# A change to a kernel

A Trainium2 kernel in raw Bass. Each change is traced through the code before it is run; then its result is given, and at the end why.

## The inputs

From the reference program:

~~~python
kernel_name = 'mk_adaln_d2_jaxref_r8_52d71f'
~~~

The reference program's inputs, by name, type and shape:

~~~text
L0_attn_x: float32 [4, 512, 256]
L0_attn_wq: float32 [256, 256]
L0_attn_bq: float32 [256]
L0_attn_wk: float32 [256, 64]
L0_attn_bk: float32 [64]
L0_attn_wv: float32 [256, 64]
L0_attn_bv: float32 [64]
L0_attn_wo: float32 [256, 256]
L0_attn_bo: float32 [256]
L0_attn_q_norm_scale: float32 [16]
L0_attn_k_norm_scale: float32 [16]
L0_ffn_weight: float32 [256, 256]
L0_ffn_scale_weight: float32 [256]
L0_ffn_bias: float32 [256]
L0_c: float32 [4, 256]
L0_wmod: float32 [256, 1536]
L1_attn_slope_rate: float32 [16, 1, 1]
L1_attn_w_qkv: float32 [6144, 256]
L1_attn_w_gate: float32 [2048, 256]
L1_attn_w_out: float32 [256, 2048]
L1_attn_norm_w: float32 [2048]
L1_ffn_gate_w: float32 [8, 256]
L1_ffn_w1: float32 [8, 256, 352]
L1_ffn_w2: float32 [8, 176, 256]
L1_ffn_sw1: float32 [176, 256]
L1_ffn_sw2: float32 [176, 256]
L1_ffn_sw3: float32 [256, 176]
L1_c: float32 [4, 256]
L1_wmod: float32 [256, 1536]
~~~

## The kernel

This version passes the check below. Parts that the changes do not touch are left out, as marked.

~~~python
from contextlib import ExitStack
import numpy as np
import concourse.bass as bass
from concourse import mybir
F32 = mybir.dt.float32
F32R = mybir.dt.float32r
F16 = mybir.dt.float16
BF16 = mybir.dt.bfloat16
U32 = mybir.dt.uint32
I32 = mybir.dt.int32
ALU = mybir.AluOpType
ACT = mybir.ActivationFunctionType
AX = mybir.AxisListType
P = 128
# ... lines 15 to 28 left out
PAIRS = H1 // 2
UNITS = 2 * B
E, I = 8, 176
FE = E * I
FA = FE + I
FT = -(-FA // P)
TE = FE // P
WF = 2 * KT * P + D
IH = I // 2
WX = KT * 2 * I + 2 * D
# ... lines 39 to 43 left out
class Names:
    def __init__(self, nc, ctx, stage):
        self.nc, self.ctx, self.stage = nc, ctx, stage
    def sb(self, name, shape, dt):
        return self.ctx.enter_context(self.nc.sbuf_tensor(f"{self.stage}_{name}", shape, dt))
    def psum(self):
        return self.ctx.enter_context(self.nc.psum_tensor(f"{self.stage}_psum", [P, 8, 512], F32))
    def sem(self, name):
        return self.nc.alloc_semaphore(f"{self.stage}_{name}")
    def sems(self, name, n):
        return [self.sem(f"{name}{k}") for k in range(n)]
def at(i, size=1):
    return slice(i, i + size) if isinstance(i, int) else bass.ds(i, size)
# ... lines 57 to 69 left out
def front_order():
# ... lines 71 to 89 left out
    order = ([("L stats", 0), ("L rstd", 0)] + decays(0, 5) + [("mod", 0), ("mod copy", 0), ("L norm", 0), ("cast",),
             ("xt", 0)] + decays(5, 7) + [("pj", 0, 0)] + decays(7, 8) + [("pj", 0, 1), ("mod", 1), ("sq", 0), ("std", 0),
             ("rms", 0), ("krot", 0), ("kt", 0), ("rp", 0), ("qt", 0, 0), ("mod", 2), ("mod copy", 1), ("va", 0),
             ("rp", 1), ("mod copy", 2)] + scores(0)[:2] + [("rp", 2)] + scores(0)[2:] + [("mod", 3)] + decays(8, 10)
             + [("mod copy", 3)])
# ... lines 95 to 166 left out
class Carried:
    def __init__(self, t):
        half = t["yacc"][:, 0:2, :].rearrange("p t n -> p (t n)").bitcast(F16)
        self.wo = half[:, 0:KT * D].rearrange("p (k n) -> p k n", k=KT)
        self.bias, self.ones_row = half[:, KT * D:KT * D + D], half[:, KT * D + D:KT * D + D + P]
# ... lines 172 to 175 left out
class LastPost:
# ... lines 177 to 202 left out
    def scalar_aot(self, nc, act):
        act.wait_ge(self.ao_turned, 1)
        nc.scalar.copy(self.left.aot, self.ps[:, self.bank, :].bitcast(F16)[:, 0:KT * S].rearrange("p (k n) -> p k n", k=KT)
# ... lines 206 to 276 left out
    def scalar_ht(self, nc, act, i):
# ... lines 278 to 289 left out
        nc.scalar.copy(self.t["h_parts"][:, 0, :, b * S:], self.ht[:, :, :]).then_inc(self.high_done, 1)
    def lower(self, eng, engine, i):
        hp, cols = self.t["h_parts"], slice((B - 1) * S, B * S)
        eng.wait_ge(self.high_done, i + 1)
        engine.tensor_tensor(hp[:, 1, :, cols], self.ht[:, :, :], hp[:, 0, :, cols].bitcast(F32), ALU.subtract
# ... lines 295 to 304 left out
def front_stage(nc, t, d):
# ... lines 306 to 318 left out
    with ExitStack() as ctx:
# ... lines 320 to 360 left out
        wraw = t["wraw"][:, :].rearrange("p (k n) -> p k n", k=KT)
# ... lines 362 to 377 left out
        decays = ([t["wraw"][:, i * S:(i + 1) * S] for i in range(4)]
                  + [t["yacc"][:, TB + 2 * i:TB + 2 * i + 2, :].rearrange("p t n -> p (t n)") for i in range(6)])
        slot_full = n.sems("slot_full", SLOTS)
        cond_loaded, slope_loaded, x_loaded = n.sem("cond_loaded"), n.sem("slope_loaded"), n.sems("x_loaded", B)
        wmod_loaded, wqkv_loaded, wo_loaded = n.sems("wmod_loaded", 4), n.sem("wqkv_loaded"), n.sem("wo_loaded")
        bias_loaded, tables_loaded, ffn_loaded = n.sem("bias_loaded"), n.sem("tables_loaded"), n.sem("ffn_loaded")
        next_loaded, kt_loaded, stored = n.sem("next_loaded"), n.sems("kt_loaded", G0), n.sem("stored")
# ... lines 385 to 395 left out
        w_scaled, w_high, w_ready = n.sem("w_scaled"), n.sem("w_high"), n.sem("w_ready")
# ... lines 397 to 417 left out
        def filled(eng, ev):
            m = place[ev]
            eng.wait_ge(slot_full[m % SLOTS], m // SLOTS + 1)
        def emptied(eng, ev):
            eng.wait_ge(freed[ev[0]], number[ev])
        MODS = ((0, (0, 1)), (0, (2, 3, 4, 5)), (1, (0, 1, 2)), (1, (3, 4, 5)))
# ... lines 424 to 428 left out
        with nc.Block() as block:
            @block.sync
            def _(sp):
# ... lines 432 to 469 left out
                sp.dma_start(t["wraw"][:, :].rearrange("p (k n) -> p k n", k=KT), d["w1p"][0]).then_inc(next_loaded, 16)
# ... lines 471 to 474 left out
            def _(pe):
                for ev in order:
# ... lines 477 to 482 left out
                    if kind == "mod":
                        l, parts = MODS[ev[1]]
# ... lines 485 to 489 left out
                        for i, c in enumerate(parts):
# ... lines 491 to 496 left out
                    elif kind == "gb":
                        pe.wait_ge(ones_ready, 1)
                        pe.wait_ge(diag_ready, ev[1] + 1)
                        for half in range(2):
                            for part in range(2):
                                last = nc.tensor.matmul(out[:, half, :], ones[:, :], diag[:, part, half, :],
# ... lines 503 to 614 left out
            def _(act):
# ... lines 616 to 619 left out
                for ev in order:
# ... lines 621 to 627 left out
                    elif kind == "cast":
                        act.wait_ge(wqkv_loaded, 16)
                        nc.scalar.copy(wqkv[:, :, :], wqkv32).then_inc(wqkv_cast, 1)
                        act.wait_ge(bias_loaded, 16)
                        act.wait_ge(bias_zeroed, 1)
                        nc.scalar.copy(bias[0:1, :], bias32).then_inc(bias_cast, 1)
                    elif kind == "gb":
# ... lines 635 to 639 left out
                        nc.scalar.copy(t["gate"][:, ev[1]].rearrange("p (c b) n -> p c (b n)", c=2), banks(ev)
                                       ).then_inc(gates_copied, 1)
                        if ev[1] == 0:
                            act.wait_ge(ones_set, 1)
                            act.wait_ge(wo_loaded, 16)
                            nc.scalar.copy(wo[:, :, :], wo32).then_inc(wo_cast, 1)
                    elif kind == "w0":
                        act.wait_ge(next_loaded, 16)
                        nc.scalar.copy(w0[:, 0], wraw[:, :, 0:2 * P]).then_inc(w0_high, 1)
                    elif kind == "w ffn":
                        act.wait_ge(w_scaled, 1)
                        nc.scalar.copy(wp[:, 0], wffn).then_inc(w_high, 1)
                    elif kind == "diag" and ev[1] == 0:
                        act.wait_ge(ones_set, 1)
                        nc.scalar.copy(ones[:, :], ones32[:, :]).then_inc(ones_ready, 1)
# ... lines 655 to 668 left out
                    elif kind == "pj":
# ... lines 670 to 676 left out
                        nc.scalar.copy(qkv[:, 2 * i:2 * i + 2, :], banks(ev)[:, :, 0:QKV0]).then_inc(qkv_done, 1)
# ... lines 678 to 686 left out
                    elif kind == "kt":
# ... lines 688 to 692 left out
                        nc.scalar.copy(kall[:, b % 2, :], banks16(ev)[:, 0:S]).then_inc(kt_done, 1)
                    elif kind == "qt":
                        filled(act, ev)
                        nc.scalar.copy(qt[:, ev[2], :], banks16(ev)[:, 0:S]).then_inc(qt_done, 1)
                    elif kind == "q2":
                        filled(act, ev)
                        nc.scalar.copy(qt2[:, ev[1] % G0, :], banks16(ev)[:, 0:S]).then_inc(qt2_done, 1)
# ... lines 700 to 706 left out
                    elif kind == "at":
# ... lines 708 to 711 left out
                        nc.scalar.copy(aot[:, :, :], banks16(ev)[:, 0:KT * S].rearrange("p (k n) -> p k n", k=KT)
                                       ).then_inc(aot_done, 1)
                    elif kind == "ta":
# ... lines 715 to 721 left out
                        nc.scalar.copy(hp[:, 0, :, b * S:(b + 1) * S], ht[:, :, :]).then_inc(a_high, 1)
                    elif kind == "tb":
# ... lines 724 to 730 left out
                        nc.scalar.copy(hp[:, 0, :, b * S:(b + 1) * S], ht[:, :, :]).then_inc(b_high, 1)
            @block.vector
            def _(dve):
# ... lines 734 to 762 left out
                def columns(l):
# ... lines 764 to 776 left out
                    nc.vector.tensor_tensor(gpart[:, 1, 2 * l:2 * l + 2], gb, gpart[:, 0, 2 * l:2 * l + 2].bitcast(F32),
                                            ALU.subtract).then_inc(gate_parts, 1)
                for ev in order:
                    kind = ev[0]
                    if kind == "mod copy":
                        l, parts = MODS[ev[1]]
                        ev = ("mod", ev[1])
                        filled(dve, ev)
                        nc.vector.tensor_copy(t["mod"][:, l, parts[0]:parts[-1] + 1].rearrange("p c k b -> p (c k b)"),
                                              banks(ev)[:, 0, 0:len(parts) * KT * B]).then_inc(mod_copied, 1)
                        dve.wait_ge(mod_copied, ev[1] + 1)
                        for c in parts:
# ... lines 789 to 793 left out
                    elif kind == "w0":
                        dve.wait_ge(w0_high, 1)
                        nc.vector.tensor_tensor(w0[:, 1], wraw[:, :, 0:2 * P], w0[:, 0].bitcast(F32), ALU.subtract
                                                ).then_inc(w0_ready, 1)
                    elif kind == "w ffn":
# ... lines 799 to 801 left out
                        dve.wait_ge(w_high, 1)
                        nc.vector.tensor_tensor(wp[:, 1], wffn, wp[:, 0].bitcast(F32), ALU.subtract).then_inc(w_ready, 1)
# ... lines 804 to 843 left out
                    elif ev == ("krot", 0):
# ... lines 845 to 853 left out
                        nc.vector.tensor_tensor(own[:, :, :, 0:hd], rc_[:, :, H0:NH, 0:hd], rs_[:, :, H0:NH, hd:D0],
                                                ALU.subtract).then_inc(k_roped, 1)
                        nc.vector.tensor_tensor(own[:, :, :, hd:D0], rc_[:, :, H0:NH, hd:D0], rs_[:, :, H0:NH, 0:hd],
                                                ALU.add).then_inc(k_roped, 1)
                    elif kind == "rp":
# ... lines 859 to 869 left out
                        nc.vector.tensor_tensor(q[:, :, :, 0:hd], rc_[:, :, heads, 0:hd], rs_[:, :, heads, hd:D0], ALU.subtract)
# ... lines 871 to 880 left out
                    elif kind == "rope":
# ... lines 882 to 887 left out
                        nc.vector.tensor_tensor(q[:, :, :, 0:hd], rc_[:, :, 0:H0, 0:hd], rs_[:, :, 0:H0, hd:D0], ALU.subtract)
# ... lines 889 to 933 left out
                    elif kind in ("A low", "B low"):
# ... lines 935 to 938 left out
                        nc.vector.tensor_tensor(hp[:, 1, :, cols], ht[:, :, :], hp[:, 0, :, cols].bitcast(F32),
                                                ALU.subtract).then_inc(low, 1)
            @block.gpsimd
            def _(pool):
# ... lines 943 to 974 left out
                for ev in order:
# ... lines 976 to 1021 left out
                    elif kind == "krot" and ev[1]:
# ... lines 1023 to 1032 left out
                        nc.gpsimd.tensor_tensor(own[:, :, :, 0:hd], rc_[:, :, H0:NH, 0:hd], rs_[:, :, H0:NH, hd:D0],
                                                ALU.subtract).then_inc(k_roped, 1)
# ... lines 1035 to 1068 left out
def expert_raw(t):
    return t["wraw"][:, 0:2 * WF].rearrange("p (i n) -> p i n", i=2)
class LateNorm:
# ... lines 1072 to 1127 left out
    def vector_norm(self, nc, dve, n, b):
        dve.wait_ge(self.rstd_done, n + 1)
        for tt in range(TB):
            last = nc.vector.tensor_scalar(self.t["yacc"][:, b * TB + tt, :], self.t["x"][:, b * TB + tt, :],
                                           self.mv[:, tt, 0:1], self.rstd[:, tt:tt + 1], ALU.subtract, ALU.mult)
# ... lines 1133 to 1145 left out
    def scalar_high(self, nc, act, n, b):
        act.wait_ge(self.ht_done, n * KT + KT)
        nc.scalar.copy(self.t["h_parts"][:, 0, :, b * S:(b + 1) * S], self.ht[:, :, :]).then_inc(self.high_done, 1)
    def vector_low(self, nc, dve, n, b):
# ... lines 1150 to 1152 left out
        nc.vector.tensor_tensor(hp[:, 1, :, cols], self.ht[:, :, :], hp[:, 0, :, cols].bitcast(F32),
                                ALU.subtract).then_inc(self.low_done, 1)
# ... lines 1155 to 1162 left out
def attention1_stage(nc, t, d):
# ... lines 1164 to 1175 left out
    with ExitStack() as ctx:
        n = Names(nc, ctx, "attn1")
        wraw = t["wraw"][:, :].rearrange("p (k n) -> p k n", k=KT)
# ... lines 1179 to 1204 left out
        ring_full = n.sems("ring_full", RING)
        w_loaded, wo_loaded, mask_loaded = n.sem("w_loaded"), n.sem("wo_loaded"), n.sems("mask_loaded", 2)
        w_hi, w_ready = n.sems("w_hi", 3), n.sems("w_ready", 3)
        norm_loaded, norm_halved = n.sem("norm_loaded"), n.sem("norm_halved")
        wo_scaled, wo_hi, wo_ready = n.sem("wo_scaled"), n.sem("wo_hi"), n.sem("wo_ready")
        q_silu, q_hi, q_ready = n.sem("q_silu"), n.sem("q_hi"), n.sem("q_ready")
        k_silu, k_hi, k_ready = n.sem("k_silu"), n.sem("k_hi"), n.sem("k_ready")
        v_silu, v_hi, v_ready = n.sem("v_silu"), n.sem("v_hi"), n.sem("v_ready")
        gate_done = n.sem("gate_done")
        p_masked, p_hi, p_ready = n.sem("p_masked"), n.sem("p_hi"), n.sem("p_ready")
        o_full, gated, y_hi, y_ready = n.sem("o_full"), n.sem("gated"), n.sem("y_hi"), n.sem("y_ready")
        squared, summed = n.sem("squared"), n.sem("summed")
# ... lines 1217 to 1222 stand in the diff
            m = place[task]
            if task in first_tasks:
                return
            i = ring_tasks.index(task) - RING
            missing = 1 if isinstance(it, int) and it == PAIRS - 1 and i >= 0 and ring_tasks[i] in unmade else 0
            made_before = 1 if m % RING < AHEAD else 0
            eng.wait_ge(ring_full[m % RING], it * turns + (m // RING + 1 - missing - made_before))
        def emptied(eng, task, it):
            kind, u = task[0], task[1]
            if kind == "s":
                eng.wait_ge(p_masked, it * (UNITS * NB) + (u * NB + task[2] + 1))
            elif kind == "v":
                eng.wait_ge(v_silu, it * (2 * B) + (u + task[2] + 1))
            elif kind == "g":
                eng.wait_ge(gate_done, it * UNITS + (u + 1))
            else:
                eng.wait_ge({"q": q_silu, "k": k_silu}[kind], it * UNITS + (u + 2))
# ... lines 1240 to 1245 stand in the diff
            body(0, True, False)
            with eng.Fori(1, PAIRS - 1) as it:
                body(it, False, False)
            body(PAIRS - 1, False, True)
        with nc.Block() as block:
            @block.sync
            def _(sp):
                sp.dma_start(normw[:, :], d["norm_w"]).then_inc(norm_loaded, 16)
                for h in range(2):
                    sp.dma_start(mask[:, h, :], t["decay_dram"][h]).then_inc(mask_loaded[h], 16)
                sp.dma_start(woraw[:, :, :], d["wout"][0]).then_inc(wo_loaded, 16)
                sp.wait_ge(empty_set, 4)
                zeros = empty[:, :].unsqueeze(1).to_broadcast([P, B * TB, ROW - 1])
                ends = no_token[:, :].rearrange("p (e i) -> p e i", e=E)
                region = t["rows_dram"].rearrange("(e i p) n -> e p i n", e=E, p=P)
                sp.dma_start(region[E - 1, :, :, 0:ROW - 1], zeros).then_inc(emptied_rows, 16)
# ... lines 1262 to 1271 stand in the diff
                    sp.dma_start(woraw[:, :, :], d["wout"][bass.ds(it + 1, 1)].rearrange("a p k n -> (a p) k n")
                                 ).then_inc(wo_loaded, 16)
                    for h in range(2):
                        sp.wait_ge(p_masked, it * (UNITS * NB) + (UNITS - 1 + h) * NB)
                        sp.dma_start(mask[:, h, :], t["decay_dram"][bass.ds(it * 2 + (2 + h), 1)].rearrange(
# ... lines 1277 to 1282 stand in the diff
                sp.wait_ge(emptied_rows, 2 * 16 * E)
            @block.tensor
            def _(pe):
                def project(task, it):
                    kind, u = task[0], task[1]
                    unit = u + 1 if kind in "qk" else u
                    pair, unit = it + unit // UNITS, unit % UNITS
# ... lines 1290 to 1315 left out
                def output(task):
                    i = task[2]
                    for half in range(2):
                        tt = 2 * i + half
                        for m, (h, (a, c)) in enumerate([(h, tc) for h in range(2) for tc in TERMS]):
                            last = nc.tensor.matmul(ps[:, Y_BANK + i, half * D:(half + 1) * D],
# ... lines 1322 to 1409 left out
                for j in range(NB):
                    values(j, UNITS - 1, PAIRS - 1)
                pe.wait_ge(y_added, PAIRS * 2 * B - 2)
                for h in range(2):
                    pe.wait_ge(y_ready, PAIRS * UNITS - 1 + h)
                    for i in range(2):
                        for half in range(2):
                            tt = 2 * i + half
                            for m, (a, c) in enumerate(TERMS):
                                last = nc.tensor.matmul(ps[:, Y_BANK + i, half * D:(half + 1) * D],
                                                        yp[:, a, h, tt * P:(tt + 1) * P], wop[:, c, h, :],
                                                        start=(h == 0 and half == 0 and m == 0),
                                                        stop=(h == 1 and half == 1 and m == 2))
                        if h == 1:
                            last.then_inc(y_full, 1)
                pe.wait_ge(summed, PAIRS * UNITS)
# ... lines 1426 to 1435 left out
            def _(act):
                def split_weights(part, it):
                    if not isinstance(it, int) or it:
                        act.wait_ge(w_loaded, it * 16)
                    nc.scalar.copy(wp[:, 0, :, PART[part]], wraw[:, :, PART[part]]).then_inc(w_hi[part], 1)
                def silu_split(task, which, unit, it):
# ... lines 1442 to 1448 left out
                    nc.scalar.copy(qkp[:, (unit + 1) % 2, 0, which, :], qk[:, which, :]).then_inc(hi_sem, 1)
# ... lines 1450 to 1454 left out
                def values_of(i, u, it):
# ... lines 1456 to 1463 left out
                    nc.scalar.copy(vp[:, b % 2, 0, 2 * i:2 * i + 2, :], v[:, 2 * i:2 * i + 2, :]).then_inc(v_hi, 1)
                def scores_hi(u, j, it):
# ... lines 1466 to 1469 left out
                    nc.scalar.copy(pp[:, u % 2, 0, cols], p[:, cols]).then_inc(p_hi, 1)
                def finish_unit(u, it):
                    h = u % 2
                    act.wait_ge(gated, it * UNITS + (u + 1))
                    if h == 0 and late(it, u, 2):
                        act.wait_ge(y_full, it * (2 * B) + u)
                    nc.scalar.copy(yp[:, 0, h, :], y[:, h, :]).then_inc(y_hi, 1)
                    if late(it, u, 2):
                        act.wait_ge(summed, it * UNITS + (u - 1))
                    nc.scalar.activation(sq[:, h, :], ps[:, O_BANK + h, :], ACT.Square).then_inc(squared, 1)
                split_weights(1, 0)
                post.scalar_aot(nc, act)
                silu_split(("k", -1), 1, -1, 0)
                silu_split(("q", -1), 0, -1, 0)
                split_weights(0, 0)
                split_weights(2, 0)
                def body(it, first, last_pair):
                    for u in range(UNITS):
                        more = not (last_pair and u == UNITS - 1)
# ... lines 1489 to 1510 left out
                            late_norm.scalar_high(nc, act, 0, 0)
                        if first and u == 3:
                            post.scalar_norm(nc, act, 1)
                        if u % 2 == 0:
                            values_of(0, u, it)
                        scores_hi(u, 3, it)
                        if u % 2 == 0:
                            values_of(1, u, it)
                        gate_of(u, it)
                        if first and u == 0:
                            post.scalar_norm(nc, act, 0)
                        if u == 2:
                            if first:
                                act.wait_ge(post.ff_made, 1)
                            else:
                                act.wait_ge(y_full, it * (2 * B))
                            act.wait_ge(wo_scaled, it * 2 + 2)
                            nc.scalar.copy(wop[:, 0], woraw[:, :, :]).then_inc(wo_hi, 1)
# ... lines 1529 to 1534 left out
                act.wait_ge(raw_loaded, 48)
                nc.scalar.copy(t["rwp"][:, 0], t["rw"][:, :, :]).then_inc(rw_high, 1)
                for u in (UNITS - 2, UNITS - 1):
                    finish_unit(u, PAIRS - 1)
                act.wait_ge(routed, 1)
            @block.vector
            def _(dve):
                def low(out, whole, high, ready):
                    nc.vector.tensor_tensor(out, whole, high.bitcast(F32), ALU.subtract).then_inc(ready, 1)
# ... lines 1544 to 1574 left out
                def weights_low(part, it):
                    dve.wait_ge(w_hi[part], it + 1)
                    low(wp[:, 1, :, PART[part]], wraw[:, :, PART[part]], wp[:, 0, :, PART[part]], w_ready[part])
# ... lines 1578 to 1652 left out
                y_low(UNITS - 2, PAIRS - 1)
                for i in range(2):
                    add_output(UNITS - 1, i, PAIRS - 1)
                gate_unit(UNITS - 1, PAIRS - 1)
                y_low(UNITS - 1, PAIRS - 1)
# ... lines 1658 to 1661 left out
                for i in range(2):
                    add_output(UNITS + 1, i, PAIRS - 1)
                late_norm.vector_norm(nc, dve, 1, 1)
            @block.gpsimd
            def _(pool):
# ... lines 1667 to 1672 left out
                def weights_low(part, it):
                    pool.wait_ge(w_hi[part], it + 1)
                    nc.gpsimd.tensor_tensor(wp[:, 1, :, PART[part]], wraw[:, :, PART[part]],
                                            wp[:, 0, :, PART[part]].bitcast(F32), ALU.subtract).then_inc(w_ready[part], 1)
                def sum_unit(u, it):
                    b, h = (u % UNITS) // 2, u % 2
                    pool.wait_ge(squared, it * UNITS + (u + 1))
                    if h == 1:
# ... lines 1681 to 1686 stand in the diff
                for part in (1, 0, 2):
                    weights_low(part, 0)
                post.pool_rstd(nc, pool, 0)
                def body(it, first, last_pair):
                    for u in range(UNITS):
                        if first and u == 1:
                            nc.gpsimd.memset(yacc[:, NT - TB:NT, :], 0.0).then_inc(zeroed, 1)
                            nc.gpsimd.memset(ssq[:, S:2 * S], 0.0).then_inc(sums_zeroed, 1)
                            post.pool_biased(nc, pool)
                        if first and u == 3:
                            post.pool_rstd(nc, pool, 1)
                            nc.gpsimd.memset(ssq[:, 3 * S:4 * S], 0.0).then_inc(sums_zeroed, 1)
                            pool.wait_ge(sums_zeroed, 4)
                        if late(it, u, 2):
                            if first and u == 2:
                                pool.wait_ge(sums_zeroed, 3)
# ... lines 1703 to 1708 stand in the diff
                                                    ALU.subtract).then_inc(wo_ready, 1)
                        if last_pair and u == NORM_AT:
                            late_norm.pool_rms(nc, pool, 0, 0)
                            late_norm.pool_update(nc, pool, 0, 0)
                        if last_pair and u == TURN_AT - 1:
                            late_norm.pool_rstd(nc, pool, 0)
                        if last_pair and u == NEXT_AT:
# ... lines 1716 to 1719 left out
                for u in (UNITS - 2, UNITS - 1):
                    sum_unit(u, PAIRS - 1)
                late_norm.pool_rstd(nc, pool, 1)
class Router:
# ... lines 1724 to 1780 left out
    def scalar_logits(self, nc, act, b, bank, logits_t):
        if b:
            act.wait_ge(self.logits_t_made, b)
        nc.scalar.copy(logits_t, bank[0:E, :]).then_inc(self.logits_t_done, 1)
# ... lines 1785 to 1793 left out
    def vector_choose(self, nc, dve, b, bank):
# ... lines 1795 to 1804 left out
        nc.vector.tensor_tensor(self.lead[:, :], self.best[:, :, 0], self.best[:, :, 1], ALU.subtract).then_inc(self.lead_done, 1)
# ... lines 1806 to 1893 left out
class JointNorm:
# ... lines 1895 to 1972 left out
    def scalar_high(self, nc, act, b):
        act.wait_ge(self.ht_done, b * KT)
        nc.scalar.copy(self.t["h_parts"][:, 0, :, b * S:(b + 1) * S], self.ht[:, :, :]).then_inc(self.high_done, 1)
    def vector_low(self, nc, dve, b):
# ... lines 1977 to 1979 left out
        nc.vector.tensor_tensor(hp[:, 1, :, cols], self.ht[:, :, :], hp[:, 0, :, cols].bitcast(F32),
                                ALU.subtract).then_inc(self.low_done, 1)
def experts_stage(nc, t, d):
    x, hh = t["x"], t["h_parts"]
    raw = t["wraw"]
    FS = FT - TE
    G_BANK, U_BANK, T_BANK, Y_BANK, R_BANK, ROUTE_BANK = 0, 1, 2, 4, 6, 7
    with ExitStack() as ctx:
        n = Names(nc, ctx, "experts")
# ... lines 1989 to 1995 stand in the diff
        rows_out = n.sb("rows_out", [P, 2, TB, ROW], F32)
        hidp = n.sb("hidp", [P, 2, 2, S], F32R)
        logits_t = raw[0:E, FS * WF:FS * WF + S]
        ps = t["psum"]
        norm = JointNorm(n, t, ps)
        route = Router(n, raw[:, WX:WX + SLOTS1 * E], raw[:, FS * WF:])
        spare = t["gate"][:, 0:2].rearrange("p l b n -> p (l b n)")
        hid = spare[:, 0:2 * S].rearrange("p (r n) -> p r n", r=2)
        upd = spare[:, 2 * S:4 * S].rearrange("p (t n) -> p t n", t=TB)
        sg = t["yacc"][:, 0:TB, :].rearrange("p t n -> p (t n)").rearrange("p (r n) -> p r n", r=2)
        rowt = t["yacc"][:, TB:, :].rearrange("p t n -> p (t n)")[:, 0:RING1 * ROW].rearrange("p (r n) -> p r n", r=RING1)
        result = raw[:, 0:RING1 * D].rearrange("p (r n) -> p r n", r=RING1)
        results = wx[:, :, :, :].rearrange("p a e n -> p (a e n)")[:, 0:2 * NT * D].bitcast(F32).rearrange(
# ... lines 2009 to 2019 stand in the diff
        upd_done, x_added = n.sem("upd_done"), n.sem("x_added")
        rows_made, rows_read, scattered = n.sem("rows_made"), n.sem("rows_read"), n.sems("scattered", 2)
        row_full, y_sent = n.sems("row_full", RING1), n.sems("y_sent", RING1)
        turned, t_high, t_low, h_made, t_silu, t_hid = (
            n.sem(s) for s in ("turned", "t_high", "t_low", "h_made", "t_silu", "t_hid"))
        hid_turned, ht_high, ht_low, y_made, y_scaled = (
            n.sem(s) for s in ("hid_turned", "ht_high", "ht_low", "y_made", "y_scaled"))
        results_in, pair_made = n.sems("results_in", len(PARTS)), n.sem("pair_made")
        y_sum, y_gated, x_final, stored = n.sem("y_sum"), n.sem("y_gated"), n.sem("x_final"), n.sem("stored")
        def bank(i):
# ... lines 2030 to 2037 stand in the diff
            return hh[0:IH, part, :, S + j % 2 * P:S + (j % 2 + 1) * P]
        def rows(b):
            return slice(b * TB, (b + 1) * TB)
        def free_rows(eng, b):
            if b >= 2:
                eng.wait_ge(scattered[b % 2], b // 2 * 2 * TB * 16)
        with nc.Block() as block:
# ... lines 2045 to 2055 stand in the diff
                    sp.wait_ge(scattered[c], B * TB * 16)
                for j in range(TILES):
                    r = j % RING1
                    if j >= RING1:
                        sp.wait_ge(turned, j - RING1 + 1)
                        sp.wait_ge(route.addressed, j - RING1 + 1)
                    at_block = sp.value_load(route.block_i[0:1, j:j + 1], min_val=0, max_val=E * B * TB - 1)
                    sp.dma_start(rowt[:, r, :], rows_dram[bass.ds(at_block, 1)].rearrange("a p n -> (a p) n")
# ... lines 2064 to 2076 left out
            def _(pe):
# ... lines 2078 to 2093 left out
                def gates(c):
                    b, f = c // FS, c % FS
                    if b == 0:
                        pe.wait_ge(s_low, f + 1)
# ... lines 2098 to 2104 left out
                def ups(c):
# ... lines 2106 to 2109 left out
                    hidden(1, U_BANK, c % FS, c // FS, u_made)
                def down(c):
                    b, f = c // FS, c % FS
# ... lines 2113 to 2115 left out
                    for tt in range(TB):
                        for m, (a, w) in enumerate(TERMS):
                            last = nc.tensor.matmul(ps[:, Y_BANK + tt // 2, tt % 2 * D:(tt % 2 + 1) * D],
                                                    hidp[:, c % 2, a, tt * P:(tt + 1) * P], wsh(w, f)[:, 2 * KT * P:WF],
                                                    start=(f == 0 and m == 0 and tt % 2 == 0),
                                                    stop=(f == FS - 1 and m == 2 and tt % 2 == 1 and b < B - 1))
                    last.then_inc(down_done, 1)
                def token_rows(b, half):
                    if b == 0 and half == 0:
                        pe.wait_ge(ident_ready, 1)
                    else:
                        pe.wait_ge(rows_read, 2 * b + half)
                    if b:
                        pe.wait_ge(norm.low_done, b)
                    for i in range(2):
                        tt = b * TB + half * 2 + i
# ... lines 2132 to 2168 left out
                rank(3)
                gates(4)
                route.tensor_count(nc, pe, bank(ROUTE_BANK))
                ups(4)
                down(2)
                gates(5)
                down(3)
# ... lines 2176 to 2183 stand in the diff
                    pe.wait_ge(row_full[j % RING1], (j // RING1 + 1) * 16)
                    if j >= 2:
                        pe.wait_ge(t_low, j - 1)
                    for k in range(KT):
                        last = nc.tensor.transpose(ps[:, j % 2, k * P:(k + 1) * P], rowt[:, j % RING1, k * P:(k + 1) * P],
                                                   t["ident"][:, :])
                    last.then_inc(turned, 1)
# ... lines 2191 to 2194 left out
                def hidden_of(j, e):
# ... lines 2196 to 2198 left out
                    for m, (k, (a, c)) in enumerate([(k, tc) for k in range(KT) for tc in TERMS]):
                        last = nc.tensor.matmul(ps[:, 2 + j % 2, 0:2 * I], turned_rows(j, a)[:, k, :],
                                                wx[:, c, bass.ds(e, 1), k * 2 * I:(k + 1) * 2 * I].rearrange("p e n -> p (e n)"),
# ... lines 2202 to 2211 left out
                def down_of(j, e):
# ... lines 2213 to 2215 left out
                    for m, (i, (a, c)) in enumerate([(i, tc) for i in range(2) for tc in TERMS]):
                        col = KT * 2 * I + i * D
                        last = nc.tensor.matmul(ps[:, 6 + j % 2, 0:D], turned_hidden(j, a)[:, i, :],
                                                wx[0:IH, c, bass.ds(e, 1), col:col + D].rearrange("p e n -> p (e n)"),
# ... lines 2220 to 2243 left out
                for half in range(2):
                    for c in range(2):
                        tt = (B - 1) * TB + 2 * half
                        last = nc.tensor.matmul(bank(Y_BANK + half), t["ident"][:, :],
                                                results[:, c, tt:tt + 2, :].rearrange("p t n -> p (t n)"),
                                                start=False, stop=(c == 1))
                    last.then_inc(pair_made, 1)
            @block.scalar
# ... lines 2252 to 2260 stand in the diff
                    act.wait_ge(g_made, c + 1)
                    if c >= 2:
                        act.wait_ge(hid_done, c - 1)
                    nc.scalar.activation(sg[:, c % 2, :], bank(G_BANK), ACT.Silu).then_inc(silu_done, 1)
                def high(c):
                    act.wait_ge(hid_done, c + 1)
                    if c >= 2:
                        act.wait_ge(down_done, c - 1)
                    nc.scalar.copy(hidp[:, c % 2, 0, :], hid[:, c % 2, :]).then_inc(hid_high, 1)
                def take_rows(b, half):
                    act.wait_ge(rows_made, 2 * b + half + 1)
                    free_rows(act, b)
                    nc.scalar.copy(rows_out[:, b % 2, 2 * half:2 * half + 2, 0:D],
# ... lines 2274 to 2280 left out
                def norm_high(b):
                    norm.scalar_high(nc, act, b)
                nc.scalar.copy(identr[:, :], t["ident"][:, :]).then_inc(ident_ready, 1)
                shared_high(0)
                copy_logits(0)
                shared_high(1)
                norm_ht(1)
# ... lines 2288 to 2294 stand in the diff
                take_rows(1, 0)
                take_rows(1, 1)
                high(0)
# ... lines 2298 to 2304 stand in the diff
                norm_rows(3)
                silu(2)
                copy_logits(2)
# ... lines 2308 to 2331 stand in the diff
                    if j < TILES:
                        act.wait_ge(turned, j + 1)
                        if j == 0:
                            act.wait_ge(down_done, LATE)
                        if j >= 2:
                            act.wait_ge(h_made, j - 1)
                        nc.scalar.copy(turned_rows(j, 0), bank(j % 2)[:, 0:D].rearrange("p (k n) -> p k n", k=KT)
# ... lines 2339 to 2348 left out
                    if 0 <= j < TILES:
# ... lines 2350 to 2352 left out
                        nc.scalar.copy(turned_hidden(j, 0), ps[0:IH, 4 + j % 2, 0:2 * P].rearrange("p (k n) -> p k n", k=2)
                                       ).then_inc(ht_high, 1)
                    j = s - 3
                    if j >= 0:
                        r = j % RING1
                        act.wait_ge(y_made, j + 1)
                        act.wait_ge(route.addressed, j + 1)
# ... lines 2360 to 2366 stand in the diff
                                             scale=route.weight[:, r:r + 1]).then_inc(y_scaled, 1)
                act.wait_ge(t_hid, TILES)
                silu(LATE)
                silu(LATE + 1)
                high(LATE)
                high(LATE + 1)
            @block.vector
            def _(dve):
                def shared_low(f):
# ... lines 2376 to 2385 stand in the diff
                    if c >= 2:
                        dve.wait_ge(hid_low, c - 1)
                    nc.vector.tensor_tensor(hid[:, c % 2, :], bank(U_BANK), sg[:, c % 2, :], ALU.mult).then_inc(hid_done, 1)
                def lower(c):
                    dve.wait_ge(hid_high, c + 1)
                    nc.vector.tensor_tensor(hidp[:, c % 2, 1, :], hid[:, c % 2, :], hidp[:, c % 2, 0, :].bitcast(F32),
                                            ALU.subtract).then_inc(hid_low, 1)
                def output(b):
                    dve.wait_ge(down_done, (b + 1) * FS)
# ... lines 2395 to 2438 left out
                norm_shift(2)
                choose(1)
                stats(3)
                meta(1)
                slots(1)
                hide(1)
                lower(0)
# ... lines 2446 to 2477 stand in the diff
                    if j < TILES:
                        dve.wait_ge(t_high, j + 1)
                        nc.vector.tensor_tensor(turned_rows(j, 1), bank(j % 2)[:, 0:D].rearrange("p (k n) -> p k n", k=KT),
                                                turned_rows(j, 0).bitcast(F32), ALU.subtract).then_inc(t_low, 1)
                    j = s - 1
                    if 0 <= j < TILES:
                        dve.wait_ge(t_silu, j + 1)
# ... lines 2485 to 2494 left out
                    if 0 <= j < TILES:
                        dve.wait_ge(ht_high, j + 1)
                        nc.vector.tensor_tensor(turned_hidden(j, 1), ps[0:IH, 4 + j % 2, 0:2 * P].rearrange(
                            "p (k n) -> p k n", k=2), turned_hidden(j, 0).bitcast(F32), ALU.subtract).then_inc(ht_low, 1)
# ... lines 2499 to 2513 left out
                for half in range(2):
                    part = slice((B - 1) * TB + 2 * half, (B - 1) * TB + 2 * half + 2)
                    dve.wait_ge(pair_made, half + 1)
                    nc.vector.tensor_tensor(upd[:, 2 * half:2 * half + 2, :],
                                            ps[:, Y_BANK + half, :].rearrange("p (t n) -> p t n", t=2),
                                            t["gate"][:, 3, B - 1:B, :].to_broadcast([P, 2, D]), ALU.mult).then_inc(y_gated, 1)
                    dve.wait_ge(y_gated, 5 + half)
                    nc.vector.tensor_tensor(x[:, part, :], x[:, part, :], upd[:, 2 * half:2 * half + 2, :], ALU.add
                                            ).then_inc(x_final, 1)
            @block.gpsimd
            def _(pool):
                def scatter(b, half):
                    pool.wait_ge(route.slot_done, b + 1)
                    pool.wait_ge(route.meta_set, b + 1)
                    pool.wait_ge(rows_read, 2 * b + half + 1)
                    for tt in (2 * half, 2 * half + 1):
                        for c in range(2):
                            nc.gpsimd.indirect_dma_start(
                                t["rows_dram"], bass.IndirectOffsetOnAxis(ap=route.slot[:, b, c, tt:tt + 1], axis=0),
# ... lines 2533 to 2546 left out
                for j in range(TILES):
                    r = j % RING1
                    pool.wait_ge(y_scaled, j + 1)
                    nc.gpsimd.indirect_dma_start(
                        t["y_dram"], bass.IndirectOffsetOnAxis(ap=route.to[:, r:r + 1], axis=0),
                        result[:, r, :], None).then_inc(y_sent[r], 16)
ALL_STAGES = [front_stage, attention1_stage, experts_stage]
def build(nc, ins, out):
    d = dram_views(ins)
    with ExitStack() as ctx:
        n = Names(nc, ctx, "all")
        t = {
# ... lines 2559 to 2568 left out
            "rms": n.sb("rms", [P, NT], F32),
            "ones1": n.sb("ones1", [P, 1], F32),
            "wraw": n.sb("wraw", [P, KT * 8 * P], F32),
            "rw": n.sb("rw", [P, KT, E], F32),
            "wop": n.sb("wop", [P, 2, KT, D], F32R),
            "psum": n.psum(),
            "rwp": n.sb("rwp", [P, 2, KT, E], F32R),
# ... lines 2576 to 2581 stand in the diff
            before = nc.snapshot_sems()
            stage(nc, t, d)
            if stage is not ALL_STAGES[-1]:
                nc.clear_and_free_semaphores(nc.allocated_since(before))
                nc.all_engine_barrier()
def dram_views(ins):
    return {
# ... lines 2589 to 2606 left out
        "wx": ins["wx"],
    }
def laid_out(i):
# ... lines 2610 to 2634 left out
    for p in range(PAIRS):
# ... lines 2636 to 2639 left out
    r["wout"] = np.ascontiguousarray(a["L1_attn_w_out"].T.reshape(PAIRS, 2, P, D).transpose(0, 2, 1, 3))
# ... lines 2641 to 2654 left out
    r["wx"] = np.ascontiguousarray(np.concatenate([w1, w2.reshape(E, P, 2 * D)], 2))
    return r
def kernel(**inputs):
# ... lines 2658 to 2661 left out
    ins = {k: nc.dram_tensor(f"in_{k}", v.shape, mybir.dt.from_np(v.dtype), kind="ExternalInput").ap()
           for k, v in arrays.items()}
    out = nc.dram_tensor("out", (P, NT, D), F32, kind="ExternalOutput").ap()
# ... lines 2665 to 2667 left out
~~~

## The check

Each version is built for the chip and then run in the instruction-level simulator with its race detector on. The run must end, and the outputs must be finite and agree with the reference within bounds. A version can fail by a data race, a semaphore race, a deadlock, NaN or inf, wrong values, a read of memory that it has not written, or a refusal by the build. The simulator fills memory that was never written with NaN and refuses most reads of bytes that still belong to an earlier tile.

## Change 1, to the kernel above

~~~diff
--- before.py
+++ after.py
@@ -1217,6 +1217,7 @@
         y_full, y_added = n.sem("y_full"), n.sem("y_added")
         zeroed, raw_loaded, ones_set = n.sem("zeroed"), n.sem("raw_loaded"), n.sem("ones_set")
         empty_set, emptied_rows = n.sem("empty_set"), n.sem("emptied_rows")
+        wx_loaded, wx_high, wx_split, wx_stored = n.sem("wx_loaded"), n.sem("wx_high"), n.sem("wx_split"), n.sem("wx_stored")
         def bank(task):
             return ps[:, place[task] % RING, :]
         def filled(eng, task, it):
@@ -1240,6 +1241,10 @@
         PART = (slice(0, 2 * P), slice(2 * P, 7 * P), slice(7 * P, 8 * P))
         COLUMN = {("q", 0): 0, ("k", 0): P, ("q", 1): 2 * P, ("k", 1): 3 * P, ("g", 0): 4 * P, ("v", 0): 5 * P,
                   ("g", 1): 7 * P}
+        WH = WX // 2
+        staged = t["wraw"][:, 0:3 * WH]
+        wx_low = (staged[:, 0:WH], staged[:, 2 * WH:3 * WH])
+        wx_hi = staged[:, WH:2 * WH].bitcast(F32R)
         def late(it, u, units):
             return not isinstance(it, int) or it * UNITS + u >= units
         def over_pairs(eng, body):
@@ -1262,10 +1267,21 @@
                 with nc.allow_non_contiguous_dma(reason="one number per row"):
                     for e in range(E):
                         sp.dma_start(region[e, :, :, ROW - 1:ROW], ends[:, e, :].unsqueeze(2)).then_inc(emptied_rows, 16)
+                def split_expert(it):
+                    for half in range(2):
+                        sp.dma_start(wx_low[half], d["wx"][bass.ds(it, 1), :, half * WH:(half + 1) * WH].rearrange(
+                            "a p n -> (a p) n")).then_inc(wx_loaded, 16)
+                    for half in range(2):
+                        parts = t["wx_dram"][bass.ds(it, 1), :, :, half * WH:(half + 1) * WH].rearrange("e p a n -> (e p) a n")
+                        sp.wait_ge(wx_split, it * 2 + (half + 1))
+                        sp.dma_start(parts[:, 0, :], wx_hi.bitcast(F32)).then_inc(wx_stored, 16)
+                        sp.dma_start(parts[:, 1, :], wx_low[half]).then_inc(wx_stored, 16)
                 with sp.Fori(0, PAIRS - 1) as it:
                     sp.dma_start(region[bass.ds(it, 1), :, :, 0:ROW - 1].rearrange("a p i n -> (a p) i n"), zeros
                                  ).then_inc(emptied_rows, 16)
                     sp.wait_ge(w_ready[2], it + 1)
+                    split_expert(it)
+                    sp.wait_ge(wx_stored, it * 64 + 64)
                     sp.dma_start(wraw[:, :, :], d["w1p"][bass.ds(it + 1, 1)].rearrange("a p k n -> (a p) k n")
                                  ).then_inc(w_loaded, 16)
                     sp.wait_ge(wo_ready, it + 1)
@@ -1277,6 +1293,8 @@
                             "a p n -> (a p) n")).then_inc(mask_loaded[h], 16)
                 sp.dma_start(t["rw"][:, :, :], d["router"]).then_inc(raw_loaded, 16)
                 sp.wait_ge(w_ready[2], PAIRS)
+                split_expert(PAIRS - 1)
+                sp.wait_ge(wx_stored, PAIRS * 64)
                 for i in range(2):
                     sp.dma_start(expert_raw(t)[:, i, :], d["wf"][:, i, :]).then_inc(raw_loaded, 16)
                 sp.wait_ge(raw_loaded, 48)
@@ -1681,6 +1699,14 @@
                         pool.wait_ge(summed, it * UNITS + u)
                     cols = ssq[:, b * S:(b + 1) * S]
                     nc.gpsimd.tensor_tensor(cols, cols, sq[:, h, :], ALU.add).then_inc(summed, 1)
+                def split_half(half, it):
+                    pool.wait_ge(wx_loaded, it * 32 + 16 * (half + 1))
+                    if half:
+                        pool.wait_ge(wx_stored, it * 64 + 32)
+                    nc.gpsimd.tensor_tensor(wx_hi, wx_low[half], wx_low[half], ALU.max).then_inc(wx_high, 1)
+                    pool.wait_ge(wx_high, it * 2 + (half + 1))
+                    nc.gpsimd.tensor_tensor(wx_low[half].bitcast(F32R), wx_low[half], wx_hi.bitcast(F32), ALU.subtract
+                                            ).then_inc(wx_split, 1)
                 sums_zeroed = n.sem("sums_zeroed")
                 for b in (0, 2):
                     nc.gpsimd.memset(ssq[:, b * S:(b + 1) * S], 0.0).then_inc(sums_zeroed, 1)
@@ -1703,6 +1729,8 @@
                             sum_unit(u - 2, it)
                         if first and u == 2:
                             post.pool_fed(nc, pool)
+                        if u in (3, 4):
+                            split_half(u - 3, it)
                         if u == 2:
                             pool.wait_ge(wo_hi, it + 1)
                             nc.gpsimd.tensor_tensor(wop[:, 1], woraw[:, :, :], wop[:, 0].bitcast(F32),
@@ -1989,7 +2017,6 @@
         w_first, w_second = n.sb("w_first", [P, 2, WF], F32R), n.sb("w_second", [P, WF], F32R)
         w_third = t["wop"][:, :, :, :].rearrange("p a k n -> p (a k n)")[:, 0:WF]
         wx = n.sb("wx", [P, 2, E, WX], F32R)
-        xraw = n.sb("xraw", [P, WX], F32)
         spare_r = t["wop"][:, :, :, :].rearrange("p a k n -> p (a k n)")
         identr = spare_r[:, WF:WF + P]
         rwp = t["rwp"]
@@ -2009,11 +2036,10 @@
             "p (c t n) -> p c t n", c=2, n=D)
         PARTS = [slice(0, 2), slice(2, TB)] + [slice(b * TB, (b + 1) * TB) for b in range(1, B)]
         LATE = FS * (B - 1)
-        xraws = (xraw[:, :], raw[:, 0:WX])
         rows_dram = t["rows_dram"].rearrange("(b p) n -> b p n", p=P)
         ident_ready = n.sem("ident_ready")
         s_high, s_low = n.sem("s_high"), n.sem("s_low")
-        raw_loaded, w_high, w_vector = n.sems("raw_loaded", 2), n.sem("w_high"), n.sem("w_vector")
+        wx_loaded = n.sem("wx_loaded")
         g_made, u_made = n.sem("g_made"), n.sem("u_made")
         silu_done, hid_done, hid_high, hid_low, down_done = (
             n.sem(s) for s in ("silu_done", "hid_done", "hid_high", "hid_low", "down_done"))
@@ -2030,8 +2056,6 @@
             return ps[:, i, :]
         def wsh(a, f):
             return w_first[:, a, :] if f == 0 else (w_second, w_third)[a][:, :]
-        def wait_lows(eng, e):
-            eng.wait_ge(w_vector, e + 1)
         def turned_rows(j, part):
             return hh[:, part, :, j % 2 * P:(j % 2 + 1) * P]
         def turned_hidden(j, part):
@@ -2045,11 +2069,7 @@
             @block.sync
             def _(sp):
                 for e in range(E):
-                    if e == 1:
-                        sp.wait_ge(s_low, FS)
-                    if e >= 2:
-                        wait_lows(sp, e - 2)
-                    sp.dma_start(xraws[e % 2], d["wx"][e]).then_inc(raw_loaded[e % 2], 16)
+                    sp.dma_start(wx[:, :, e, :].bitcast(F32), t["wx_dram"][e]).then_inc(wx_loaded, 16)
                 sp.wait_ge(route.map_done, 2)
                 sp.wait_ge(norm.turned, (B - 1) * KT)
                 for c in range(2):
@@ -2176,8 +2196,7 @@
                 ups(5)
                 down(4)
                 down(5)
-                for e in range(E):
-                    wait_lows(pe, e)
+                pe.wait_ge(wx_loaded, 16 * E)
                 pe.wait_ge(route.map_done, 2)
                 experts = []
                 def turn(j):
@@ -2252,9 +2271,6 @@
             def _(act):
                 def shared_high(f):
                     nc.scalar.copy(wsh(0, f), expert_raw(t)[:, f, :]).then_inc(s_high, 1)
-                def w_higher(e):
-                    act.wait_ge(raw_loaded[e % 2], (e // 2 + 1) * 16)
-                    nc.scalar.copy(wx[:, 0, e, :], xraws[e % 2]).then_inc(w_high, 1)
                 def copy_logits(b):
                     route.scalar_logits(nc, act, b, bank(ROUTE_BANK if b else LOGITS_BANK), logits_t)
                 def silu(c):
@@ -2288,7 +2304,6 @@
                 norm_high(1)
                 take_rows(0, 0)
                 weigh(0)
-                w_higher(0)
                 silu(0)
                 take_rows(0, 1)
                 copy_logits(1)
@@ -2298,7 +2313,6 @@
                 norm_rows(2)
                 silu(1)
                 weigh(1)
-                w_higher(1)
                 norm_ht(2)
                 norm_high(2)
                 high(1)
@@ -2308,24 +2322,18 @@
                 norm_ht(3)
                 take_rows(2, 0)
                 norm_high(3)
-                w_higher(2)
                 weigh(2)
                 take_rows(2, 1)
                 high(2)
-                w_higher(3)
                 copy_logits(3)
                 take_rows(3, 0)
                 silu(3)
-                w_higher(4)
-                w_higher(5)
                 weigh(3)
                 take_rows(3, 1)
                 high(3)
                 silu(4)
                 high(4)
-                w_higher(6)
                 silu(5)
-                w_higher(7)
                 high(5)
                 for s in range(TILES + 3):
                     j = s
@@ -2360,7 +2368,7 @@
                         if j >= RING1:
                             act.wait_ge(y_sent[r], j // RING1 * 16)
                         elif j == 0:
-                            act.wait_ge(w_vector, E)
+                            act.wait_ge(s_low, FS)
                             act.wait_ge(route.logits_made, B)
                             act.wait_ge(route.map_done, 2)
                         nc.scalar.activation(result[:, r, :], ps[:, 6 + j % 2, 0:D], ACT.Identity,
@@ -2376,10 +2384,6 @@
                     dve.wait_ge(s_high, f + 1)
                     nc.vector.tensor_tensor(wsh(1, f), expert_raw(t)[:, f, :], wsh(0, f).bitcast(F32), ALU.subtract
                                             ).then_inc(s_low, 1)
-                def w_lower(e):
-                    dve.wait_ge(w_high, e + 1)
-                    nc.vector.tensor_tensor(wx[:, 1, e, :], xraws[e % 2], wx[:, 0, e, :].bitcast(F32), ALU.subtract
-                                            ).then_inc(w_vector, 1)
                 def hide(c):
                     dve.wait_ge(u_made, c + 1)
                     dve.wait_ge(silu_done, c + 1)
@@ -2446,32 +2450,24 @@
                 norm_shift(3)
                 norm_low(2)
                 lower(1)
-                w_lower(0)
                 hide(2)
-                w_lower(1)
                 choose(2)
                 norm_low(3)
                 meta(2)
                 slots(2)
                 lower(2)
-                w_lower(2)
-                w_lower(3)
                 output(0)
                 choose(3)
                 hide(3)
                 meta(3)
                 slots(3)
                 lower(3)
-                w_lower(4)
-                w_lower(5)
                 hide(4)
                 route.vector_map(nc, dve, bank(ROUTE_BANK))
                 output(1)
                 hide(5)
                 lower(4)
                 lower(5)
-                w_lower(6)
-                w_lower(7)
                 output(2)
                 for s in range(TILES + 2):
                     j = s
@@ -2576,6 +2572,7 @@
             "out": out,
             "rows_dram": nc.dram_tensor("expert_rows", (E * B * S, ROW), F32, kind="Internal").ap(),
             "y_dram": nc.dram_tensor("expert_results", ((2 + E) * B * S, D), F32, kind="Internal").ap(),
+            "wx_dram": nc.dram_tensor("expert_weight_parts", (E, P, 2, WX), F32, kind="Internal").ap(),
             "decay_dram": nc.dram_tensor("decay_masks", [H1, P, S], F32, kind="Internal").ap(),
         }
         for stage in ALL_STAGES:
~~~

### Trace

1. Inventory, in diff order.
- attn1 gains semaphores `wx_loaded`, `wx_high`, `wx_split`, `wx_stored`.
- `staged` is `t["wraw"][:, 0:3*WH]`: low half 0 at 0:WH, high at WH:2WH, low half 1 at 2WH:3WH.
- sync gains `split_expert(it)`: two loads, then two stores per half into `wx_dram`. It is called in the Fori and once at the end, before the next `wraw` load.
- Pool gains `split_half`, at u = 3 and u = 4 of each pair.
- experts drops `xraw`, `xraws`, `raw_loaded`, `w_high`, `w_vector`, `wait_lows`, `w_higher` and `w_lower`. It loads `wx` directly on a new `wx_loaded`.
- PE waits for `wx_loaded` 16*E, and scalar's j == 0 wait becomes `s_low` >= FS.
- `build` adds `wx_dram` (E, P, 2, WX).

2. Sizes. The printed bank slices `half * D:(half + 1) * D` in a 512-wide bank suggest D = 256, with KT = 2. `ssq[:, 3 * S:4 * S]` suggests B = 4 and UNITS = 8. Then WX = 2*2*176 + 512 = 1216, WH = 608 and 3*WH = 1824. `wraw` has KT*8*P = 2048 columns, so `staged` fits. SBUF use falls, because `xraw` goes.

3. Does the pair count match E? `emptied_rows` waits for 2*16*E. There are E increments from `ends`, one for region E-1 and PAIRS-1 from the loop. The wait names exactly the total of these increments if PAIRS = E = 8. So `bass.ds(it, 1)` for it = 0..6 plus the tail call with 7 covers all eight experts exactly once.

4. Does the staging overwrite weights still being read? `sp.wait_ge(w_ready[2], it + 1)` stands before `split_expert(it)`. The original reload of all of `wraw` stood behind this same wait. The staged range is a subset of what that reload wrote, so the readers protected before are protected now. The reload follows `wx_stored` >= it*64+64, which is four stores of 16, all landed.

5. Semaphore values for the loads, it = 0. sync issues
`sp.dma_start(wx_low[half], ...).then_inc(wx_loaded, 16)` for half 0 and then for half 1, with nothing between. Both are in flight on one semaphore, which runs from 0 to 32. Pool at u = 3 executes `pool.wait_ge(wx_loaded, it * 32 + 16 * (half + 1))`, which is >= 16, then reads `wx_low[0]`.
Can 16 be reached while load 0 is incomplete? Each load has 128 partitions, so it spreads over 16 engines that each post +1. The Trainium skill (DMA: Bandwidth & Descriptors) states that an engine's increment covers only that engine's data, and that with two DMAs on one semaphore the lower wait can pass on the second DMA's early increments. Take 10 engines done with both loads and 6 behind: the count is 20, yet six shares of `wx_low[0]` are missing. Being on the same queue does not order completion.
A middle trip, it = 3: the base is 96, the wait is for 112, and both loads can again be raising the count. The last trip, it = 7: base 224, wait 240, the same. The half 1 wait (32, 128, 256) needs every increment and is sound. The half 0 wait can be met by increments of different DMAs, and no other line orders load 0 before Pool's `ALU.max`: `w_ready[2]` precedes both loads.

6. Do other semaphores share this shape? For `wx_stored`, half 0's two stores give it*64+32. Half 1's stores are issued only after `wx_split` it*2+2, which Pool raises after its wait on it*64+32. So that wait sees only half 0's stores, plus earlier pairs already drained by it*64+64. This one closes. The experts' `wx_loaded` has eight loads in flight but only the full 128 is awaited, which is sound. In the unchanged printed code, in-flight buffers have their own semaphores (`mask_loaded[h]`, `row_full[j % RING1]`) or are awaited in total (`raw_loaded` 48).

7. Pool ordering within a half. The max writes `wx_hi` as F32R from F32 inputs. `wx_high` is awaited at it*2+half+1 before the subtract, which covers the exchange on Pool itself. The subtract works in place elementwise at the same address, and all operands are in SBUF. `wx_hi` is reused for half 1 only after half 0's stores landed (step 6). The next pair's half 0 follows the next loads, which follow it*64+64. Closed.

8. Is there a deadlock? Pool at u = 3 and 4 waits for the loads, which need `w_ready[2]` >= it+1. For it = 0 that comes before the body. The reload for it+1 needs Pool past u = 4, so `split_weights` for the next pair must not block scalar before it gives Pool its `squared` values for u = 4. Those calls are in left-out lines. The consumers suggest late placement: ("v", 0) and ("g", 0) columns are used through u = 6, so part 1 of `wp` cannot be replaced early. The printed lines show no cycle. The mask and `woraw` reloads on sync now sit behind the stores, and Pool's `wo_ready` comes at u = 2, so nothing circular appears there either.

9. Experts stage. `wx_dram` is fully stored before sync's final `wx_stored` wait and the stage barrier, so the loads read written bytes. Both halves and both parts cover all of [P, 2, WX]. `result` overlays `raw[:, 0:RING1*D]`, formerly the odd raw expert slot and first `expert_raw`. The last reader of `expert_raw` there is `shared_low`, covered by `s_low` >= FS. The router scratch at `raw[:, WX:]` lies in `expert_raw`'s columns (FS*WF = 1536). Its writers are mostly left out, so its ordering cannot be closed here. PE's `wx_loaded` 128 replaces all eight `wait_lows`.

10. Weighing. The clear fault is step 5: `wx_loaded` >= it*32+16 is satisfiable by increments from either of two outstanding DMAs, from the first pair on. It is a wait that different increments can meet; its consequence would be an unordered read of `wx_low[0]`. A detector that judges the semaphore itself would name the semaphore race, and one that judges only the bytes would name a data race. The possible deadlock and the router scratch are weaker. The forecast is a semaphore race on `wx_loaded` in the attention stage.

Verdict before the run: it fails with a semaphore race (chance of passing: 10 in 100).

### Result

The version was refused by the build.

~~~text
AssertionError: tensor_tensor on nc.gpsimd: max with in0 dt.float32, in1 dt.float32 and out dt.float32r has no Pool-engine datapath: with a floating-point out the Pool engine runs only pow, or add, subtract and mult on floating-point inputs (neuron-cc: NCC_IBIR766 "the Pool engine only supports pow/add/subtract/mult for float TensorTensor", or NCC_IXCG966 / NCC_IXCG083 when in0 is a 32- or 64-bit integer); use nc.vector.tensor_tensor
  line 1747, in _: over_pairs(pool, body)
  line 1251, in over_pairs: body(0, True, False)
  line 1733, in body: split_half(u - 3, it)
  line 1706, in split_half: nc.gpsimd.tensor_tensor(wx_hi, wx_low[half], wx_low[half], ALU.max).then_inc(wx_high, 1)
~~~

## Trying a fix

The message refuses one instruction: `tensor_tensor` on `nc.gpsimd` with `ALU.max`, float32 inputs and a float32r output. With a floating-point output, Pool runs only pow, add, subtract and mult in that form. Change 1 wrote `max` of `wx_low[half]` with itself merely to round it into `wx_hi`; the build stops while tracing `body(0, True, False)`, at `split_half(0, 0)`. The following `ALU.subtract` is permitted. A repair has to supply the rounded high part. A Pool `tensor_copy` does so without new storage, and keeps the split on Pool with its waits. Step 5's fault would show next: both loads of a pair raise `wx_loaded`, so it*32+16 can mix increments. Waiting for all 32 closes it without another semaphore.

~~~diff
--- before.py
+++ after.py
@@ -1701,8 +1701,8 @@
                     nc.gpsimd.tensor_tensor(cols, cols, sq[:, h, :], ALU.add).then_inc(summed, 1)
                 def split_half(half, it):
-                    pool.wait_ge(wx_loaded, it * 32 + 16 * (half + 1))
+                    pool.wait_ge(wx_loaded, it * 32 + 32)
                     if half:
                         pool.wait_ge(wx_stored, it * 64 + 32)
-                    nc.gpsimd.tensor_tensor(wx_hi, wx_low[half], wx_low[half], ALU.max).then_inc(wx_high, 1)
+                    nc.gpsimd.tensor_copy(wx_hi, wx_low[half]).then_inc(wx_high, 1)
                     pool.wait_ge(wx_high, it * 2 + (half + 1))
                     nc.gpsimd.tensor_tensor(wx_low[half].bitcast(F32R), wx_low[half], wx_hi.bitcast(F32), ALU.subtract
~~~

The copy has one input and no refused operator, and its F32R output should give the rounded high part. The full count of `wx_loaded` needs both loads, and the next pair's loads follow Pool's waits through `wx_split` and `wx_stored`. Risks are a refusal of this dtype pair in a Pool copy, a left-out user of `wraw` columns 1536 to 1824 in the last pair, and a cycle through left-out `split_weights` calls. A pass is somewhat more likely than not. Chance of passing: 66 in 100.

The patched version passed the check.

The run confirms that the build takes a Pool `tensor_copy` from F32 to F32R and that the whole version passes; the patched version was not run on a chip. The patch cures the refusal. The wait for it*32 + 32 was never run without the copy or the copy without it, so whether the old count would have been reported is not proven. It gives up starting half 0 while half 1 still loads; one semaphore per half would keep that overlap.

## Why change 1 failed

The operator decides the case, and order does not: the rule comes from the build, which tests each engine's operation and dtypes before any program exists. Before the change nothing on Pool needed a rounding copy here. The expert weights' high part was made by scalar's `w_higher` with `nc.scalar.copy`, and the low part by a subtract on the vector engine, so no refused form arose.

On a chip. The build refuses this version, so no program exists and nothing reaches a chip.

The trace in hindsight. Step 7 went wrong. It took up the Pool max, said that it "writes `wx_hi` as F32R from F32 inputs", and noted that "all operands are in SBUF". It checked memory and ordering, and assumed without checking that Pool has a max for floating-point `tensor_tensor`. Every Pool `tensor_tensor` printed in the passing kernel is an `ALU.add` or `ALU.subtract`. `ALU.max` was the one new operation on that engine, which marked it as the operand rule to settle first.

Step 4 also goes too far for the last call. In the loop the staged range lies within the reload of all of `wraw`, but after `split_expert(PAIRS - 1)` the original loads fill only `expert_raw`, that is 2 * WF = 1536 columns, while `staged` reaches 1824. The comparison with the old reload therefore says nothing of columns 1536 to 1824 there. Their other users in the last pair would be in left-out lines, and the run of the patched version reported no conflict.

Step 5 describes a real weakness. The Trainium skill (DMA: Bandwidth & Descriptors) says that with two DMAs in flight on one semaphore, the lower wait can pass before the first has landed, and the patched version waits for the full count of both. It could not be met first, because a build refusal precedes any run. Step 10 ranked it first without weighing the build.

To carry over. When a change adds a `tensor_tensor` on `nc.gpsimd` with a floating-point output, check the ALU operation and dtypes against what Pool runs (pow, or add, subtract and mult on floating-point inputs) before tracing its ordering.
